# A change to a kernel

A Trainium2 kernel in raw Bass. Each change is traced through the code before it is run; then its result is given, and at the end why.

## The inputs

From the reference program:

~~~python
kernel_name = 'mk_conv_preact_d1_conv_nchw64_bc1bca'
_drawn_inputs = setup_inputs
def setup_inputs(seed: int = 0):
    np.random.seed(seed)
    _w = jnp.asarray
    def _rec_inputs():
        import jax
        import jax.numpy as jnp
        _gk = jax.random.key(seed)
        x = -7.109e-05 + 0.9999 * jax.random.normal(jax.random.fold_in(_gk, 1), (16, 64, 256, 256), jnp.float32)
        return x
    x = _rec_inputs()
    def _L0_conv_setup():
        import jax, jax.numpy as jnp
        import numpy as np
        EPS = 1e-08
        QMAX = 127.0
        def _act_quant(x):
            xc = jnp.clip(x, -8.0, 8.0)
            s = jnp.maximum(jnp.max(jnp.abs(jax.lax.stop_gradient(xc))), EPS) / QMAX
            x_int = jnp.clip(jnp.round(xc / s), -QMAX, QMAX)
            return xc + jax.lax.stop_gradient(x_int * s - xc)
        def _weight_quant(w):
            s = jnp.maximum(jnp.mean(jnp.abs(w), axis=(1, 2, 3), keepdims=True), EPS)
            w_q = jnp.clip(jnp.round(w / s), -1.0, 1.0)
            return w + jax.lax.stop_gradient(w_q * s - w)
        key = jax.random.key(seed)
        k1, k2 = jax.random.split(key)
        x = jax.random.normal(k1, (16, 64, 256, 256), dtype=jnp.float32)
        w = jax.random.normal(k2, (64, 64, 1, 1), dtype=jnp.float32) * np.sqrt(2.0 / 64.0)
        return {'x': x, 'weight': w}
    _L0_conv_all = _L0_conv_setup()
    _L0_conv_in = {k: v for k, v in _L0_conv_all.items() if k in ('weight', )}
    del _L0_conv_all
    return {
        "x": x,
        "L0_conv_weight": _L0_conv_in["weight"],
    }
def setup_inputs(seed=0):
    import zlib
    import numpy as np
    out = dict(_drawn_inputs(seed))
    spreads = {}
    factors = {}
    for name, (base, spread) in spreads.items():
        noise = np.random.default_rng([zlib.crc32(name.encode()), seed]).standard_normal(out[name].shape)
        drawn = base * np.exp(spread * noise) if base else spread * noise
        out[name] = jnp.asarray(drawn.astype(out[name].dtype))
    for name, factor in factors.items():
        out[name] = (out[name] * factor).astype(out[name].dtype)
    return out
~~~

## The kernel

This version passes the check below. Lines that stand in the diff are not repeated here, as marked.

~~~python
from contextlib import ExitStack
import concourse.bass as bass
from concourse import mybir
ALU = mybir.AluOpType
ACT = mybir.ActivationFunctionType
AX_X = mybir.AxisListType.X
F32 = mybir.dt.float32
# ... lines 8 to 43 stand in the diff
            return ctx.enter_context(nc.sbuf_tensor(name, shape, dt))
# ... lines 45 to 97 stand in the diff
        maxed = sem("maxed")
# ... lines 99 to 106 stand in the diff
        peak_spread = sem("peak_spread")
# ... lines 108 to 212 stand in the diff
        def _(dve):
            steps = [0]
            def then(instruction):
                steps[0] += 1
# ... lines 217 to 274 stand in the diff
            nc.vector.tensor_scalar(peak[:, 1:2], peak[:, 0:1], QUANT_EPS * QUANT_EPS, None,
                                    ALU.max).then_inc(peak_kept, 1)
            dve.wait_ge(amax_guess, 1)
            then(nc.vector.reciprocal(amax[:, 1:2], amax[:, 0:1]))
            then(nc.vector.tensor_tensor(amax[:, 2:3], amax[:, 1:2], peak_ps, ALU.mult))
# ... lines 280 to 314 stand in the diff
        @block.tensor
# ... lines 316 to 359 stand in the diff
_OUTS = [((16, 64, 256, 256), 'float32')]
def kernel(**inputs):
    import numpy as _np
    import concourse.bacc as _bacc
    from concourse import mybir as _mybir
    from concourse.bass_utils import run_bass_kernel_spmd as _run
    nc = _bacc.Bacc("TRN2", target_bir_lowering=False, num_devices=1)
    arrays, args = {}, []
    for name in _INS:
        a = _np.ascontiguousarray(inputs[name])
        arrays[f"in_{name}_dram"] = a
        args.append(nc.dram_tensor(f"in_{name}_dram", a.shape, _mybir.dt.from_np(a.dtype), kind="ExternalInput").ap())
    for i, (shape, dtype) in enumerate(_OUTS):
        dt = _mybir.dt.from_np(_np.dtype(dtype))
        args.append(nc.dram_tensor(f"out_{i}_dram", shape, dt, kind="ExternalOutput").ap())
    preact_quant_conv_kernel(nc, *args)
    r = _run(nc, [arrays], core_ids=[0])
    return r.results[0]["out_0_dram"]
~~~

## The check

Each version is built for the chip and then run in the instruction-level simulator with its race detector on. The run must end, and the outputs must be finite and agree with the reference within bounds. A version can fail by a data race, a semaphore race, a deadlock, NaN or inf, wrong values, a read of memory that it has not written, or a refusal by the build. The simulator fills memory that was never written with NaN and refuses most reads of bytes that still belong to an earlier tile. The race detector takes semaphore waits and drains, with what follows from them, as order. Queue order serves between TensorE's matmuls and transposes, except in the row-tile case below; on another engine it does not order a compute instruction's write after an earlier compute instruction's read, whatever the distance. It also counts as data races, when nothing orders them, two engines on one PSUM bank and 32-partition quadrant, reads included; two matmuls from different row tiles of one tiling mode into one bank and quadrant; and two Pool instructions in which different Q7 cores both read or both write the same 16 partitions, the cores being counted from each operand's start partition. A wait on an engine's compute instruction covers its earlier compute instructions. Most reads of SBUF or PSUM bytes last written under another tensor's name are refused, padding included.

## Change 1, to the kernel above

~~~diff
--- before.py
+++ after.py
@@ -8,36 +8,49 @@
 BF16 = mybir.dt.bfloat16
 P = 128
 COLS = 4096
-SLOTS = 8
+HALF = COLS // 2
+KEPT = 4
+RING1 = 7
+RING2 = 8
+SLOTS = RING1 + KEPT
+TURN = 2 * RING1
 BANK = 512
-HALF = COLS // 2
+R = 8
 GROUPS_NORM = 32
 GN_EPS = 1e-5
 QUANT_EPS = 1e-8
 QMAX = 127.0
 CLIP = 8.0
 ROUND = 1.5 * 2**23
-RELOAD_LAG = 3
-PAIRED = 1088
+LAG = 3
+SUM_DVE = BANK
 def preact_quant_conv_kernel(nc: bass.Bass, x: bass.AP, weight: bass.AP, out: bass.AP):
     B, C, H, W = x.shape
     PIX = H * W
     CO = weight.shape[0]
-    assert CO == C and 2 * C == P and P % C == 0
-    group_size = (C // GROUPS_NORM) * PIX
-    GP = group_size // COLS
-    GC = P // GP
-    CHUNKS = B * C * PIX // (P * COLS)
-    TURNS = CHUNKS // SLOTS
+    assert CO == C and 2 * C == P
+    CH_G = C // GROUPS_NORM
+    group_size = CH_G * PIX
+    Q = P // R
+    CLASSES = R // CH_G
+    GP = P // CLASSES
+    CHUNKS = B * C // R
     TILES = B * C // P
     TC = PIX // COLS
-    CH_G = C // GROUPS_NORM
-    KC = P // (CH_G * GC)
-    assert GP == 32 and GC == 4 and CHUNKS == TILES * KC == TILES * TC and TC % SLOTS == 0
-    x_flat = x.rearrange("b c h w -> (b c h w)")
-    x_groups = x_flat.rearrange("(k p f) -> k p f", p=P, f=COLS)
-    x_rows = x_flat.rearrange("(t p c f) -> t c p f", t=TILES, p=P, f=COLS)
-    out_rows = out.rearrange("b c h w -> (b c h w)").rearrange("(t p c f) -> t c p f", t=TILES, p=P, f=COLS)
+    SHORT = (PIX - KEPT * COLS) // Q
+    TURNS = (CHUNKS - TC) // TURN
+    SHIFT = (-(CHUNKS - RING1)) % RING1
+    EARLY = SLOTS + KEPT
+    assert PIX // Q == COLS and TC * R == P and TILES * TC == CHUNKS
+    assert TC + TURNS * TURN == CHUNKS and TURNS == 2 * KEPT and EARLY < TC and TC == 2 * RING2
+    def sum_split(cols):
+        by_pe = {COLS: 5 * BANK, SHORT: 4 * BANK}[cols]
+        return by_pe, cols - by_pe - SUM_DVE
+    x_2d = x.rearrange("b c h w -> (b c) (h w)")
+    x_first = x_2d[0:P, KEPT * COLS:PIX].rearrange("(k r) (q f) -> k q r f", r=R, q=Q)
+    x_groups = x_2d.rearrange("(k r) (q f) -> k q r f", r=R, q=Q)
+    x_rows = x_2d.rearrange("(t p) (c f) -> t c p f", p=P, f=COLS)
+    out_rows = out.rearrange("b c h w -> (b c) (h w)").rearrange("(t p) (c f) -> t c p f", p=P, f=COLS)
     w_rows = weight.rearrange("o i a b -> o (i a b)")
     with ExitStack() as ctx:
         def sb(name, shape, dt=F32):
@@ -45,53 +58,78 @@
         def sem(name):
             return ctx.enter_context(nc.semaphore(name))
         ring = sb("ring", [P, SLOTS, COLS])
-        levels = sb("levels", [P, 2, COLS])
-        rounded = sb("rounded", [P, 2, COLS], BF16)
-        clipped = sb("clipped", [P, 2, COLS], BF16)
-        act_junk = [levels[:, 0, b * HALF:b * HALF + COLS - 2 * PAIRED] for b in range(2)]
-        dve_junk = [levels[:, 1, b * HALF:b * HALF + PAIRED] for b in range(2)]
-        act_sums = sb("act_sums", [P, SLOTS])
-        dve_sums = sb("dve_sums", [P, SLOTS])
+        halves = ring[:, :, :].rearrange("p s (h f) -> p (s h) f", h=2)
+        levels = sb("levels", [P, 2, HALF])
+        ints = sb("ints", [P, 2, HALF], BF16)
+        kept_squares = levels[:, 0, :]
+        act_junk = [ints[:, 0, b * 1024:(b + 1) * 1024] for b in range(2)]
+        dve_junk = [ints[:, 1, b * SUM_DVE:(b + 1) * SUM_DVE] for b in range(2)]
+        pair_junk = ints[:, 1, :]
+        act_sums = sb("act_sums", [P, 2])
+        dve_sums = sb("dve_sums", [P, 2])
+        kept_sums = sb("kept_sums", [P, KEPT])
+        kept_sq_sums = sb("kept_sq_sums", [P, 2 * KEPT])
+        kept_sq_maxs = sb("kept_sq_maxs", [P, 2 * KEPT])
+        kept_row = sb("kept_row", [P, 4])
+        kept_table = sb("kept_table", [P, TC])
         group_stats = sb("group_stats", [P, 2, CHUNKS])
         square_sums = sb("square_sums", [P, CHUNKS])
         square_maxs = sb("square_maxs", [P, CHUNKS])
-        var_eps = sb("var_eps", [P, CHUNKS])
-        std = sb("std", [P, CHUNKS])
-        work = sb("work", [P, 2, CHUNKS])
         largest = sb("largest", [P, 1])
         peak = sb("peak", [1, 2])
         amax = sb("amax", [P, 8])
+        row_stats = sb("row_stats", [P, 2, TILES])
         act_affine = sb("act_affine", [P, 2, TILES])
-        tile_affine = sb("tile_affine", [P, TC // SLOTS, 2, 1])
+        tile_affine = sb("tile_affine", [P, 2, 2, 1])
         out_scale = sb("out_scale", [P, 1])
-        w_wide = sb("w_wide", [P, P])
         w_small = sb("w_small", [P, 4])
-        w_below = sb("w_below", [P, P])
-        w_tern = sb("w_tern", [P, P], BF16)
         w_lhsT = sb("w_lhsT", [P, P], BF16)
         ident = sb("ident", [P, P])
-        ident_bf = sb("ident_bf", [P, P], BF16)
         neg_mean_of = sb("neg_mean_of", [P, P])
         ones_row = sb("ones_row", [1, P])
-        pick = clipped[:, :, :].rearrange("p b n -> p (b n)").bitcast(F32)[:, 0:KC * (P + GC * CH_G)]
+        own_chunk = sb("own_chunk", [P, TC])
+        bench, taken = levels[:, 1, :], [0]
+        def small(cols):
+            taken[0] += cols
+            assert taken[0] <= HALF
+            return bench[:, taken[0] - cols:taken[0]]
+        w_wide = small(P)
+        w_below = small(P)
+        w_tern = small(P // 2).bitcast(BF16)
+        ident_bf = small(P // 2).bitcast(BF16)
+        class_at = small(Q * CLASSES)
+        in_class = small(CLASSES)
+        var_eps = small(CHUNKS)
+        std = small(CHUNKS)
+        work = small(2 * CHUNKS).rearrange("p (s n) -> p s n", s=2)
+        by_row = small(2 * CHUNKS).rearrange("p (s t k) -> p s t k", s=2, t=TILES)
+        kept_work = small(TC)
         product = ctx.enter_context(nc.psum_tensor("product", [P, 2, HALF], F32))
         banks = product[:, :, :].rearrange("p h (b n) -> p (h b) n", n=BANK)
-        means_ps = [banks[:, s, 0:1] for s in range(SLOTS)]
-        w_ps = banks[:, SLOTS - 1, 0:P]
-        var_ps = banks[:, 0, 0:CHUNKS]
-        picked_ps = banks[:, 1, 0:2 * TILES].rearrange("p (s t) -> p s t", s=2)
-        row_ps = banks[0:1, 2, 0:P]
-        peak_ps = banks[:, 3, 0:1]
+        parts_ps = [banks[:, b, 0:SUM_DVE] for b in range(2)]
+        means_ps = [banks[:, 2 + b, 0:1] for b in range(2)]
+        w_ps = banks[:, 4, 0:P]
+        var_ps = banks[:, 5, 0:CHUNKS]
+        row_ps = banks[0:1, 6, 0:P]
+        peak_ps = banks[:, 7, 0:1]
         w_cleared = sem("w_cleared")
         w_loaded = sem("w_loaded")
-        zeroed = sem("zeroed")
+        filled = sem("filled")
+        masked = sem("masked")
+        masks_ready = sem("masks_ready")
         consts_ready = sem("consts_ready")
         w_tern_ready = sem("w_tern_ready")
         w_transposed = sem("w_transposed")
         w_lhsT_ready = sem("w_lhsT_ready")
-        loaded = [sem(f"loaded{s}") for s in range(SLOTS)]
+        kept_loaded = [sem(f"kept_loaded{c}") for c in range(KEPT)]
+        kept_summed = sem("kept_summed")
+        kept_means = sem("kept_means")
+        kept_squared = sem("kept_squared")
+        kept_merged = sem("kept_merged")
+        grouped = [sem(f"grouped{s}") for s in range(RING1)]
         act_summed = sem("act_summed")
         dve_summed = sem("dve_summed")
+        part_made = sem("part_made")
         mean_made = sem("mean_made")
         mean_kept = sem("mean_kept")
         squared = sem("squared")
@@ -99,8 +137,6 @@
         var_made = sem("var_made")
         var_kept = sem("var_kept")
         std_guess = sem("std_guess")
-        rstd_kept = sem("rstd_kept")
-        picked = sem("picked")
         rows_maxed = sem("rows_maxed")
         row_turned = sem("row_turned")
         peak_kept = sem("peak_kept")
@@ -108,105 +144,165 @@
         amax_guess = sem("amax_guess")
         quant_ready = sem("quant_ready")
         vec_step = sem("vec_step")
+        loaded = [sem(f"loaded{s}") for s in range(SLOTS)]
         tile_affine_set = sem("tile_affine_set")
         scaled = sem("scaled")
         round_done = sem("round_done")
         clip_done = sem("clip_done")
         multiplied = sem("multiplied")
         combined = sem("combined")
+        kept_stored = [sem(f"kept_stored{c}") for c in range(KEPT)]
         stored = [sem(f"stored{s}") for s in range(SLOTS)]
+        def slot1(i):
+            return (i + SHIFT) % RING1
+        def loads1(i, t):
+            first = [k for k in range(RING1) if slot1(k) == slot1(i)][0]
+            return t * (16 * TURN // RING1) + 16 * ((i - first) // RING1 + 1)
+        def cols1(i):
+            return SHORT if i < TC else COLS
+        def slot2(t, c):
+            if isinstance(t, int) and t == 0 and c < EARLY:
+                return RING1 + c if c < KEPT else c - KEPT
+            return (c - EARLY + TC) % RING2
+        def uses2(t, c):
+            if isinstance(t, int) and t == 0 and c < EARLY:
+                return 1
+            return t * (TC // RING2) + ((c - EARLY) // RING2 + 2)
         block = ctx.enter_context(nc.Block())
         @block.sync
         def _(sp):
+            for c in range(KEPT):
+                sp.dma_start(ring[:, RING1 + c, :], x_rows[0, c]).then_inc(kept_loaded[c], 16)
+            def load1(i, t):
+                s = slot1(i)
+                k = t * TURN + i
+                src = x_first[i] if i < TC else x_groups[k]
+                if i >= RING1:
+                    sp.wait_ge(maxed, t * TURN + (i - RING1 + 1))
+                sp.dma_start(ring[:, s, 0:cols1(i)], src).then_inc(grouped[s], 16)
+            for i in range(TC):
+                load1(i, 0)
+            with sp.Fori(0, TURNS) as t:
+                for i in range(TC, TC + TURN):
+                    load1(i, t)
+            def load2(t, c):
+                s = slot2(t, c)
+                src = x_rows[t, c]
+                sp.dma_start(ring[:, s, :], src).then_inc(loaded[s], 16)
+            for c in range(KEPT, KEPT + RING1):
+                sp.wait_ge(maxed, CHUNKS - RING1 + c - KEPT + 1)
+                load2(0, c)
+            def row_tile(t):
+                static = t if isinstance(t, int) else 2
+                for c in range(TC):
+                    s = slot2(t, c)
+                    sp.wait_ge(combined, t * (2 * TC) + 2 * (c + 1))
+                    done = kept_stored[c] if isinstance(t, int) and t == 0 and c < KEPT else stored[s]
+                    sp.dma_start(out_rows[t, c], ring[:, s, :]).then_inc(done, 16)
+                    n = static * TC + c - LAG
+                    if n < 0 or SLOTS <= n < EARLY:
+                        continue
+                    m = n + (SLOTS if n < SLOTS else RING2)
+                    if m >= CHUNKS:
+                        continue
+                    ahead = m - static * TC
+                    to_t, to_c = t + ahead // TC, ahead % TC
+                    if m < EARLY:
+                        sp.wait_ge(kept_stored[m - SLOTS], 16)
+                    else:
+                        sp.wait_ge(stored[slot2(to_t, to_c)], 16 * (uses2(to_t, to_c) - 1))
+                    load2(to_t, to_c)
+            for t in range(2):
+                row_tile(t)
+            with sp.Fori(2, TILES - 1) as t:
+                row_tile(t)
+            row_tile(TILES - 1)
+            for c in range(KEPT):
+                sp.wait_ge(kept_stored[c], 16)
             for s in range(SLOTS):
-                sp.dma_start(ring[:, s, :], x_groups[s]).then_inc(loaded[s], 16)
-            with sp.Fori(1, TURNS) as turn:
-                for s in range(SLOTS):
-                    sp.wait_ge(maxed, turn * SLOTS + (s - SLOTS + 1))
-                    sp.dma_start(ring[:, s, :], x_groups[turn * SLOTS + s]).then_inc(loaded[s], 16)
-            for s in range(SLOTS):
-                sp.wait_ge(maxed, CHUNKS - SLOTS + s + 1)
-                sp.dma_start(ring[:, s, :], x_rows[0, s]).then_inc(loaded[s], 16)
-            def row_tile(t, first=False, last=False):
-                for c in range(TC):
-                    s = c % SLOTS
-                    sp.wait_ge(combined, t * (2 * TC) + 2 * (c + 1))
-                    sp.dma_start(out_rows[t, c], ring[:, s, :]).then_inc(stored[s], 16)
-                    n = c - RELOAD_LAG + SLOTS
-                    if (first and n < SLOTS) or (last and n >= TC):
-                        continue
-                    s = n % SLOTS
-                    sp.wait_ge(stored[s], t * (16 * TC // SLOTS) + 16 * (n // SLOTS))
-                    src = x_rows[t, n] if n < TC else x_rows[t + 1, n - TC]
-                    sp.dma_start(ring[:, s, :], src).then_inc(loaded[s], 16)
-            row_tile(0, first=True)
-            with sp.Fori(1, TILES - 1) as t:
-                row_tile(t)
-            row_tile(TILES - 1, last=True)
-            for s in range(SLOTS):
-                sp.wait_ge(stored[s], 16 * CHUNKS // SLOTS)
+                last = max(n for n in range(KEPT, CHUNKS) if slot2(n // TC, n % TC) == s)
+                sp.wait_ge(stored[s], 16 * uses2(last // TC, last % TC))
         @block.gpsimd
         def _(pool):
-            pool.memset(w_wide[:, :], 0.0).then_inc(w_cleared, 1)
-            pool.memset(ident[:, :], 0.0).then_inc(zeroed, 1)
-            pool.memset(ident_bf[:, :], 0.0).then_inc(zeroed, 1)
-            pool.memset(pick, 0.0).then_inc(zeroed, 1)
-            pool.wait_ge(zeroed, 3)
-            for m in (ident, ident_bf):
-                pool.affine_select(out=m[:, :], in_=m[:, :], compare_op=ALU.not_equal, fill=1.0, base=0,
+            pool.memset(w_wide, 0.0).then_inc(w_cleared, 1)
+            pool.memset(own_chunk[:, :], 1.0).then_inc(filled, 1)
+            pool.memset(class_at, 1.0).then_inc(filled, 1)
+            pool.memset(ident[:, :], 0.0).then_inc(filled, 1)
+            pool.memset(ident_bf, 0.0).then_inc(filled, 1)
+            pool.wait_ge(filled, 4)
+            per_class = class_at.rearrange("p (q j) -> p q j", j=CLASSES)
+            tables = [(own_chunk[:, :], [[R, TC]], R), (per_class, [[R, Q], [CH_G, CLASSES]], CH_G)]
+            for table, steps, width in tables:
+                pool.affine_select(out=table, in_=table, compare_op=ALU.is_ge, fill=0.0, base=0,
+                                   pattern=[[-a, n] for a, n in steps], channel_multiplier=1).then_inc(masked, 1)
+            pool.wait_ge(masked, 2)
+            for table, steps, width in tables:
+                pool.affine_select(out=table, in_=table, compare_op=ALU.is_ge, fill=0.0, base=width - 1,
+                                   pattern=steps, channel_multiplier=-1).then_inc(masks_ready, 1)
+            for m in (ident[:, :], ident_bf):
+                pool.affine_select(out=m, in_=m, compare_op=ALU.not_equal, fill=1.0, base=0,
                                    pattern=[[-1, P]], channel_multiplier=1).then_inc(consts_ready, 1)
-            step = P + CH_G * GC
-            spots = pick.rearrange("p (k n) -> p k n", n=step)[:, :, 0:CH_G * GC]
-            spots = spots.rearrange("p k (j e) -> p k j e", e=CH_G)
-            pool.affine_select(out=spots, in_=spots, compare_op=ALU.not_equal, fill=1.0, base=0,
-                               pattern=[[0, KC], [-GP, GC], [0, CH_G]], channel_multiplier=1).then_inc(consts_ready, 1)
-        CONSTS = 2 + 1 + 1 + GC
+        CONSTS = 2 + 2
         @block.scalar
         def _(act):
             act.wait_ge(w_cleared, 1)
             for b in range(2):
                 rows = slice(b * C, (b + 1) * C)
                 act.dma_start(w_wide[rows, rows], w_rows).then_inc(w_loaded, 16)
-            def row_sums(s, loads):
-                act.wait_ge(loaded[s], loads)
-                nc.scalar.activation(act_junk[s % 2], ring[:, s, 2 * PAIRED:COLS], ACT.Copy,
-                                     accum_out=act_sums[:, s:s + 1]).then_inc(act_summed, 1)
-            def squares(s, k):
+            def sums(i, t):
+                cols, share = cols1(i), sum_split(cols1(i))[1]
+                act.wait_ge(grouped[slot1(i)], loads1(i, t))
+                nc.scalar.activation(act_junk[i % 2][:, 0:share], ring[:, slot1(i), cols - share:cols], ACT.Copy,
+                                     accum_out=act_sums[:, i % 2:i % 2 + 1]).then_inc(act_summed, 1)
+            def squares(i, t):
+                k = t * TURN + i
+                chunk = ring[:, slot1(i), 0:cols1(i)]
                 act.wait_ge(mean_kept, k + 1)
-                nc.scalar.activation(ring[:, s, :], ring[:, s, :], ACT.Square,
-                                     bias=group_stats[:, 0, bass.ds(k, 1)],
+                nc.scalar.activation(chunk, chunk, ACT.Square, bias=group_stats[:, 0, bass.ds(k, 1)],
                                      accum_out=square_sums[:, bass.ds(k, 1)]).then_inc(squared, 1)
-            row_sums(0, 16)
-            def turn_of_ring(turn, last=False):
-                for s in range(SLOTS):
-                    if s + 1 < SLOTS:
-                        row_sums(s + 1, turn * 16 + 16)
-                    elif not last:
-                        row_sums(0, turn * 16 + 32)
-                    squares(s, turn * SLOTS + s)
-            with act.Fori(0, TURNS - 1) as turn:
-                turn_of_ring(turn)
-            turn_of_ring(TURNS - 1, last=True)
+            def squares_of_kept(t):
+                act.wait_ge(kept_means, 1)
+                nc.scalar.activation(kept_squares, halves[:, bass.ds(t + 2 * RING1, 1), :], ACT.Square,
+                                     bias=kept_row[:, 1:2],
+                                     accum_out=kept_sq_sums[:, bass.ds(t, 1)]).then_inc(kept_squared, 1)
+            def turn(t, last=False):
+                for i in range(TC, TC + TURN):
+                    if not (last and i + 1 == TC + TURN):
+                        sums(i + 1, t)
+                    squares(i, t)
+                    if i == TC + 1:
+                        squares_of_kept(t)
+            sums(0, 0)
+            for i in range(TC):
+                sums(i + 1, 0)
+                squares(i, 0)
+            with act.Fori(0, TURNS - 1) as t:
+                turn(t)
+            turn(TURNS - 1, last=True)
             act.wait_ge(var_kept, 1)
-            nc.scalar.activation(std[:, :], var_eps[:, :], ACT.Sqrt).then_inc(std_guess, 1)
+            nc.scalar.activation(std, var_eps, ACT.Sqrt).then_inc(std_guess, 1)
             act.wait_ge(peak_spread, 1)
             nc.scalar.activation(amax[:, 0:1], peak_ps, ACT.Sqrt).then_inc(amax_guess, 1)
             act.wait_ge(quant_ready, 1)
-            def row_tile(t, first=False):
+            def row_tile(t):
                 for c in range(TC):
-                    h = c // SLOTS
-                    if c % SLOTS == 0:
-                        nc.scalar.activation(tile_affine[:, h, :, :], act_affine[:, :, bass.ds(t, 1)],
+                    a = c // RING2
+                    if c % RING2 == 0:
+                        nc.scalar.activation(tile_affine[:, a, :, :], act_affine[:, :, bass.ds(t, 1)],
                                              ACT.Copy).then_inc(tile_affine_set, 1)
-                        act.wait_ge(tile_affine_set, t * (TC // SLOTS) + (h + 1))
-                    s = c % SLOTS
-                    act.wait_ge(loaded[s], t * (16 * TC // SLOTS) + 16 * (TURNS + c // SLOTS + 1))
-                    if not (first and c < 2):
-                        act.wait_ge(round_done, t * TC + (c - 1))
-                    nc.scalar.activation(levels[:, c % 2, :], ring[:, s, :], ACT.Identity,
-                                         bias=tile_affine[:, h, 1, :],
-                                         scale=tile_affine[:, h, 0, :]).then_inc(scaled, 1)
-            row_tile(0, first=True)
+                        act.wait_ge(tile_affine_set, t * 2 + (a + 1))
+                    s = slot2(t, c)
+                    if isinstance(t, int) and t == 0 and c < KEPT:
+                        act.wait_ge(kept_loaded[c], 16)
+                    else:
+                        act.wait_ge(loaded[s], 16 * uses2(t, c))
+                    for h in range(2):
+                        if not (isinstance(t, int) and t == 0 and c == 0):
+                            act.wait_ge(round_done, t * (2 * TC) + (2 * c + h - 1))
+                        nc.scalar.activation(levels[:, h, :], halves[:, 2 * s + h, :], ACT.Identity,
+                                             bias=tile_affine[:, a, 1, :],
+                                             scale=tile_affine[:, a, 0, :]).then_inc(scaled, 1)
+            row_tile(0)
             with act.Fori(1, TILES) as t:
                 row_tile(t)
         @block.vector
@@ -217,58 +313,100 @@
                 instruction.then_inc(vec_step, 1)
                 dve.wait_ge(vec_step, steps[0])
             nc.vector.memset(ones_row[:, :], 1.0).then_inc(consts_ready, 1)
-            then(nc.vector.memset(neg_mean_of[:, :], 0.0))
-            for g in range(GC):
-                rows = slice(g * GP, (g + 1) * GP)
-                nc.vector.memset(neg_mean_of[rows, rows], -1.0 / group_size).then_inc(consts_ready, 1)
+            dve.wait_ge(masks_ready, 2)
+            then(nc.vector.tensor_reduce(in_class, class_at.rearrange("p (q j) -> p j q", j=CLASSES), AX_X, ALU.add))
+            nc.vector.tensor_scalar(neg_mean_of[:, :].rearrange("p (q j e) -> p q j e", q=Q, j=CLASSES),
+                                    in_class.rearrange("p (q j e) -> p q j e", q=1, e=1)
+                                    .broadcast_to([P, Q, CLASSES, CH_G]),
+                                    -1.0 / group_size, None, ALU.mult).then_inc(consts_ready, 1)
             dve.wait_ge(w_loaded, 32)
-            then(nc.vector.tensor_reduce(w_small[:, 0:1], w_wide[:, :], AX_X, ALU.add,
-                                         apply_absolute_value=True))
+            then(nc.vector.tensor_reduce(w_small[:, 0:1], w_wide, AX_X, ALU.add, apply_absolute_value=True))
             then(nc.vector.tensor_scalar(w_small[:, 1:2], w_small[:, 0:1], 1.0 / C, QUANT_EPS, ALU.mult, ALU.max))
             then(nc.vector.tensor_scalar(w_small[:, 2:3], w_small[:, 1:2], 0.5, None, ALU.mult))
             then(nc.vector.tensor_scalar(w_small[:, 3:4], w_small[:, 1:2], -0.5, None, ALU.mult))
-            then(nc.vector.tensor_scalar(w_below[:, :], w_wide[:, :], w_small[:, 3:4], None, ALU.is_lt))
-            nc.vector.scalar_tensor_tensor(w_tern[:, :], w_wide[:, :], w_small[:, 2:3], w_below[:, :],
+            then(nc.vector.tensor_scalar(w_below, w_wide, w_small[:, 3:4], None, ALU.is_lt))
+            nc.vector.scalar_tensor_tensor(w_tern, w_wide, w_small[:, 2:3], w_below,
                                            ALU.is_gt, ALU.subtract).then_inc(w_tern_ready, 1)
             dve.wait_ge(w_transposed, 1)
             nc.vector.tensor_copy(w_lhsT[:, :], w_ps).then_inc(w_lhsT_ready, 1)
-            def row_sums(s, loads):
-                dve.wait_ge(loaded[s], loads)
-                nc.vector.scalar_tensor_tensor(dve_junk[s % 2], ring[:, s, 0:PAIRED], 0.0, ring[:, s, PAIRED:2 * PAIRED],
-                                               ALU.add, ALU.add,
-                                               accum_out=dve_sums[:, s:s + 1]).then_inc(dve_summed, 1)
-            def keep_mean(s, k):
+            for c in range(KEPT):
+                dve.wait_ge(kept_loaded[c], 16)
+                then(nc.vector.scalar_tensor_tensor(pair_junk, halves[:, 2 * (RING1 + c), :], 0.0,
+                                                    halves[:, 2 * (RING1 + c) + 1, :], ALU.add, ALU.add,
+                                                    accum_out=kept_sums[:, c:c + 1]))
+            then(nc.vector.tensor_reduce(kept_row[:, 0:1], kept_sums[:, :], AX_X, ALU.add))
+            nc.vector.tensor_scalar(kept_table[:, :], own_chunk[:, :], kept_row[:, 0:1], None,
+                                    ALU.mult).then_inc(kept_summed, 1)
+            def sums(i, t):
+                by_pe = sum_split(cols1(i))[0]
+                dve.wait_ge(part_made, t * TURN + (i + 1))
+                nc.vector.scalar_tensor_tensor(dve_junk[i % 2], parts_ps[i % 2], -float(group_size // GP),
+                                               ring[:, slot1(i), by_pe:by_pe + SUM_DVE], ALU.mult, ALU.add,
+                                               accum_out=dve_sums[:, i % 2:i % 2 + 1]).then_inc(dve_summed, 1)
+            def keep_mean(i, t):
+                k = t * TURN + i
                 dve.wait_ge(mean_made, k + 1)
-                nc.vector.tensor_copy(group_stats[:, 0, bass.ds(k, 1)], means_ps[s]).then_inc(mean_kept, 1)
-            def maxima(s, k):
+                nc.vector.tensor_copy(group_stats[:, 0, bass.ds(k, 1)], means_ps[i % 2]).then_inc(mean_kept, 1)
+            def maxima(i, t):
+                k = t * TURN + i
                 dve.wait_ge(squared, k + 1)
-                nc.vector.tensor_reduce(square_maxs[:, bass.ds(k, 1)], ring[:, s, :], AX_X, ALU.max).then_inc(maxed, 1)
-            row_sums(0, 16)
-            row_sums(1, 16)
+                nc.vector.tensor_reduce(square_maxs[:, bass.ds(k, 1)], ring[:, slot1(i), 0:cols1(i)], AX_X,
+                                        ALU.max).then_inc(maxed, 1)
+            def maxima_of_kept(t):
+                dve.wait_ge(kept_squared, t + 1)
+                return nc.vector.tensor_reduce(kept_sq_maxs[:, bass.ds(t, 1)], kept_squares, AX_X, ALU.max)
+            def merge_kept():
+                then(nc.vector.tensor_reduce(kept_row[:, 2:3], kept_sq_sums[:, :], AX_X, ALU.add))
+                nc.vector.scalar_tensor_tensor(square_sums[:, 0:TC], own_chunk[:, :], kept_row[:, 2:3],
+                                               square_sums[:, 0:TC], ALU.mult, ALU.add).then_inc(kept_merged, 1)
+                then(nc.vector.tensor_reduce(kept_row[:, 3:4], kept_sq_maxs[:, :], AX_X, ALU.max))
+                then(nc.vector.scalar_tensor_tensor(square_maxs[:, 0:TC], own_chunk[:, :], kept_row[:, 3:4],
+                                                    square_maxs[:, 0:TC], ALU.mult, ALU.max))
+            def turn(t, last=False):
+                for i in range(TC, TC + TURN):
+                    if not (last and i + 2 >= TC + TURN):
+                        sums(i + 2, t)
+                    if not (last and i + 1 >= TC + TURN):
+                        keep_mean(i + 1, t)
+                    else:
+                        dve.wait_ge(var_made, 1)
+                        nc.vector.tensor_scalar(var_eps, var_ps, -1.0, GN_EPS,
+                                                ALU.mult, ALU.add).then_inc(var_kept, 1)
+                    maxima(i, t)
+                    if i == TC + 1:
+                        if last:
+                            then(maxima_of_kept(t))
+                            merge_kept()
+                        else:
+                            maxima_of_kept(t)
+            sums(0, 0)
+            sums(1, 0)
             keep_mean(0, 0)
-            def turn_of_ring(turn, last=False):
-                for s in range(SLOTS):
-                    k = turn * SLOTS + s
-                    if not (last and s + 2 >= SLOTS):
-                        row_sums((s + 2) % SLOTS, turn * 16 + 16 * (1 + (s + 2) // SLOTS))
-                    if not (last and s + 1 >= SLOTS):
-                        keep_mean((s + 1) % SLOTS, k + 1)
-                    maxima(s, k)
-            with dve.Fori(0, TURNS - 1) as turn:
-                turn_of_ring(turn)
-            turn_of_ring(TURNS - 1, last=True)
+            for i in range(TC):
+                sums(i + 2, 0)
+                keep_mean(i + 1, 0)
+                maxima(i, 0)
+            dve.wait_ge(mean_kept, TC)
+            then(nc.vector.tensor_tensor(kept_work, own_chunk[:, :], group_stats[:, 0, 0:TC], ALU.mult))
+            nc.vector.tensor_reduce(kept_row[:, 1:2], kept_work, AX_X, ALU.add).then_inc(kept_means, 1)
+            with dve.Fori(0, TURNS - 1) as t:
+                turn(t)
+            turn(TURNS - 1, last=True)
             half_rstd = group_stats[:, 1, :]
-            dve.wait_ge(var_made, 1)
-            nc.vector.tensor_scalar(var_eps[:, :], var_ps, -1.0, GN_EPS, ALU.mult, ALU.add).then_inc(var_kept, 1)
             dve.wait_ge(std_guess, 1)
-            then(nc.vector.reciprocal(work[:, 0, :], std[:, :]))
-            then(nc.vector.tensor_tensor(work[:, 1, :], work[:, 0, :], var_eps[:, :], ALU.mult))
-            then(nc.vector.tensor_tensor(work[:, 0, :], work[:, 1, :], std[:, :], ALU.add))
-            nc.vector.reciprocal(half_rstd, work[:, 0, :]).then_inc(rstd_kept, 1)
-            dve.wait_ge(rstd_kept, 1)
+            then(nc.vector.reciprocal(work[:, 0, :], std))
+            then(nc.vector.tensor_tensor(work[:, 1, :], work[:, 0, :], var_eps, ALU.mult))
+            then(nc.vector.tensor_tensor(work[:, 0, :], work[:, 1, :], std, ALU.add))
+            then(nc.vector.reciprocal(half_rstd, work[:, 0, :]))
+            dve.wait_ge(maxed, CHUNKS)
             then(nc.vector.tensor_tensor(work[:, 0, :], square_maxs[:, :], half_rstd, ALU.mult))
             then(nc.vector.tensor_tensor(work[:, 1, :], work[:, 0, :], half_rstd, ALU.mult))
             nc.vector.tensor_reduce(largest[:, :], work[:, 1, :], AX_X, ALU.max).then_inc(rows_maxed, 1)
+            own = own_chunk[:, :].rearrange("p (t k) -> p t k", t=1).broadcast_to([P, TILES, TC])
+            stats = group_stats[:, :, :].rearrange("p s (t k) -> p s t k", k=TC)
+            for i in range(2):
+                then(nc.vector.tensor_tensor(by_row[:, i, :, :], stats[:, i, :, :], own, ALU.mult))
+            then(nc.vector.tensor_reduce(row_stats[:, :, :], by_row, AX_X, ALU.add))
             dve.wait_ge(row_turned, 1)
             then(nc.vector.tensor_reduce(peak[:, 0:1], row_ps, AX_X, ALU.max))
             then(nc.vector.tensor_scalar(peak[:, 0:1], peak[:, 0:1], 4.0, CLIP * CLIP, ALU.mult, ALU.min))
@@ -280,35 +418,32 @@
             then(nc.vector.tensor_tensor(amax[:, 3:4], amax[:, 2:3], amax[:, 0:1], ALU.add))
             then(nc.vector.reciprocal(amax[:, 4:5], amax[:, 3:4]))
             then(nc.vector.tensor_scalar(amax[:, 5:6], amax[:, 4:5], 4.0 * QMAX, None, ALU.mult))
-            dve.wait_ge(picked, 1)
-            then(nc.vector.tensor_scalar(act_affine[:, 0, :], picked_ps[:, 1, :], amax[:, 5:6], None, ALU.mult))
-            then(nc.vector.tensor_tensor(act_affine[:, 1, :], act_affine[:, 0, :], picked_ps[:, 0, :], ALU.mult))
+            then(nc.vector.tensor_scalar(act_affine[:, 0, :], row_stats[:, 1, :], amax[:, 5:6], None, ALU.mult))
+            then(nc.vector.tensor_tensor(act_affine[:, 1, :], act_affine[:, 0, :], row_stats[:, 0, :], ALU.mult))
             nc.vector.tensor_scalar(out_scale[:, :], amax[:, 3:4], 0.5 / QMAX, w_small[:, 1:2],
                                     ALU.mult, ALU.mult).then_inc(quant_ready, 1)
             dve.wait_ge(quant_ready, 1)
-            def quantise(b, k, first=False):
-                dve.wait_ge(scaled, k + 1)
-                nc.vector.tensor_scalar(rounded[:, b, :], levels[:, b, :], ROUND, -ROUND,
+            def quantise(h, u):
+                dve.wait_ge(scaled, u + 1)
+                nc.vector.tensor_scalar(ints[:, h, :], levels[:, h, :], ROUND, -ROUND,
                                         ALU.add, ALU.add).then_inc(round_done, 1)
-                dve.wait_ge(round_done, k + 1)
-                if not first:
-                    dve.wait_ge(multiplied, k * 2 - 2)
-                nc.vector.tensor_scalar(clipped[:, b, :], rounded[:, b, :], QMAX, -QMAX,
+                dve.wait_ge(round_done, u + 1)
+                nc.vector.tensor_scalar(ints[:, h, :], ints[:, h, :], QMAX, -QMAX,
                                         ALU.min, ALU.max).then_inc(clip_done, 1)
-            def combine(s, k):
-                for h in range(2):
-                    cols = slice(h * HALF, (h + 1) * HALF)
-                    dve.wait_ge(multiplied, k * 2 + h + 1)
-                    nc.vector.scalar_tensor_tensor(ring[:, s, cols], product[:, h, :], out_scale[:, :],
-                                                   ring[:, s, cols], ALU.mult, ALU.add).then_inc(combined, 1)
-            quantise(0, 0, first=True)
-            def row_tile(t, first=False, last=False):
+            def combine(s, h, u):
+                dve.wait_ge(multiplied, u + 1)
+                part = halves[:, 2 * s + h, :]
+                nc.vector.scalar_tensor_tensor(part, product[:, h, :], out_scale[:, :], part,
+                                               ALU.mult, ALU.add).then_inc(combined, 1)
+            quantise(0, 0)
+            def row_tile(t, last=False):
                 for c in range(TC):
-                    k = t * TC + c
-                    if not (last and c + 1 == TC):
-                        quantise((c + 1) % 2, k + 1, first=first and c < 1)
-                    combine(c % SLOTS, k)
-            row_tile(0, first=True)
+                    for h in range(2):
+                        u = t * (2 * TC) + (2 * c + h)
+                        if not (last and c + 1 == TC and h == 1):
+                            quantise(1 - h, u + 1)
+                        combine(slot2(t, c), h, u)
+            row_tile(0)
             with dve.Fori(1, TILES - 1) as t:
                 row_tile(t)
             row_tile(TILES - 1, last=True)
@@ -316,44 +451,58 @@
         def _(pe):
             pe.wait_ge(consts_ready, CONSTS)
             pe.wait_ge(w_tern_ready, 1)
-            pe.matmul(w_ps, w_tern[:, :], ident_bf[:, :], start=True, stop=True).then_inc(w_transposed, 1)
-            def mean(s, k):
-                out_col = means_ps[s]
-                pe.wait_ge(act_summed, k + 1)
-                pe.matmul(out_col, neg_mean_of[:, :], act_sums[:, s:s + 1], start=True, stop=False)
-                pe.wait_ge(dve_summed, k + 1)
-                pe.matmul(out_col, neg_mean_of[:, :], dve_sums[:, s:s + 1],
+            pe.matmul(w_ps, w_tern, ident_bf, start=True, stop=True).then_inc(w_transposed, 1)
+            def part(i, t):
+                by_pe = sum_split(cols1(i))[0]
+                pe.wait_ge(grouped[slot1(i)], loads1(i, t))
+                for n in range(by_pe // BANK):
+                    mm = pe.matmul(parts_ps[i % 2], neg_mean_of[:, :], ring[:, slot1(i), n * BANK:(n + 1) * BANK],
+                                   start=(n == 0), stop=(n + 1 == by_pe // BANK))
+                mm.then_inc(part_made, 1)
+            def mean(i, t):
+                pe.wait_ge(dve_summed, t * TURN + (i + 1))
+                pe.matmul(means_ps[i % 2], neg_mean_of[:, :], dve_sums[:, i % 2:i % 2 + 1], start=True, stop=False)
+                if i < TC:
+                    if i == 0:
+                        pe.wait_ge(kept_summed, 1)
+                    pe.matmul(means_ps[i % 2], neg_mean_of[:, :], kept_table[:, i:i + 1], start=False, stop=False)
+                pe.wait_ge(act_summed, t * TURN + (i + 1))
+                pe.matmul(means_ps[i % 2], neg_mean_of[:, :], act_sums[:, i % 2:i % 2 + 1],
                           start=False, stop=True).then_inc(mean_made, 1)
-            with pe.Fori(0, TURNS) as turn:
-                for s in range(SLOTS):
-                    mean(s, turn * SLOTS + s)
+            def turn(t, last=False):
+                for i in range(TC, TC + TURN):
+                    mean(i, t)
+                    if not (last and i + 2 >= TC + TURN):
+                        part(i + 2, t)
+            part(0, 0)
+            part(1, 0)
+            for i in range(TC):
+                mean(i, 0)
+                part(i + 2, 0)
+            with pe.Fori(0, TURNS - 1) as t:
+                turn(t)
+            turn(TURNS - 1, last=True)
+            pe.wait_ge(kept_merged, 1)
             pe.wait_ge(squared, CHUNKS)
             pe.matmul(var_ps, neg_mean_of[:, :], square_sums[:, :], start=True, stop=True).then_inc(var_made, 1)
-            pe.wait_ge(rstd_kept, 1)
-            stats = group_stats[:, :, :].rearrange("p s (t k) -> p s t k", k=KC)
-            for k in range(KC):
-                mm = pe.matmul(picked_ps, pick[:, k * P:(k + 1) * P], stats[:, :, :, k],
-                               start=(k == 0), stop=(k == KC - 1))
-            mm.then_inc(picked, 1)
             pe.wait_ge(rows_maxed, 1)
             pe.matmul(row_ps, largest[:, :], ident[:, :], start=True, stop=True).then_inc(row_turned, 1)
             pe.wait_ge(peak_kept, 1)
             pe.matmul(peak_ps, ones_row[:, :], peak[:, 1:2], start=True, stop=True).then_inc(peak_spread, 1)
             pe.wait_ge(w_lhsT_ready, 1)
             pe.wait_ge(quant_ready, 1)
-            def row_tile(t, first=False):
+            def row_tile(t):
                 for c in range(TC):
-                    k = t * TC + c
-                    pe.wait_ge(clip_done, k + 1)
                     for h in range(2):
-                        if not (first and c == 0):
-                            pe.wait_ge(combined, k * 2 + (h - 1))
+                        u = t * (2 * TC) + (2 * c + h)
+                        pe.wait_ge(clip_done, u + 1)
+                        if not (isinstance(t, int) and t == 0 and c == 0):
+                            pe.wait_ge(combined, u - 1)
                         for n in range(HALF // BANK):
-                            col = h * HALF + n * BANK
                             mm = pe.matmul(product[:, h, n * BANK:(n + 1) * BANK], w_lhsT[:, :],
-                                           clipped[:, c % 2, col:col + BANK], start=True, stop=True)
+                                           ints[:, h, n * BANK:(n + 1) * BANK], start=True, stop=True)
                         mm.then_inc(multiplied, 1)
-            row_tile(0, first=True)
+            row_tile(0)
             with pe.Fori(1, TILES) as t:
                 row_tile(t)
 _INS = ['x', 'L0_conv_weight']
~~~

### Trace

1. The diff, hunk by hunk.
 - Constants: RING1=7, RING2=8, KEPT=4, SLOTS=11, TURN=14, R=8, LAG=3. Shapes become CHUNKS=128, TILES=8, TC=16, Q=16, SHORT=3072, TURNS=8, SHIFT=5, EARLY=15.
 - Buffers: `ring` has 11 slots. `levels` and `ints` are half size; constants and scratch lie in `levels[:, 1, :]`, junk in `ints`. PSUM: `parts_ps` banks 0-1, `means_ps` 2-3, `w_ps` 4, `var_ps` 5, `row_ps` 6, `peak_ps` 7.
 - Semaphores: `kept_*`, `grouped`, `part_made`, `filled`, `masked`, `masks_ready` and `kept_stored` are new; `rstd_kept`, `picked` and `zeroed` go.
 - SP: kept loads, phase 1 ring of 7, phase 2 ring by `slot2`/`uses2`.
 - Pool: masks. ACT, DVE, PE: split sums, kept chunks, half-chunk quantisation.

2. Space, in bytes per partition. `ring` 11*16384=180224, `levels` 16384, `ints` 8192: 204800. `group_stats` 1024, the two square tables 1024, `neg_mean_of`, `ident` and `ones_row` 1536, `w_lhsT` 256, `kept_table`, `own_chunk`, `row_stats` and `act_affine` 256: 208896. The small ones add 192: 209088. The Trainium skill's SBUF page gives about 208 KiB usable, 212992. It fits, with about 3,700 left for padding. The bench takes 128+128+64+64+64+4+128+128+256+256+16=1236 of 2048 columns.

3. Masks. `affine_select` keeps p-8k>=0, then 7-p+8k>=0, so `own_chunk[p,k]` is 1 for k=p//8. `class_at` keeps 0<=p-8q-2j<=1, so `in_class[p,j]` marks j=(p%8)//2. `filled` reaches 4 from four memsets, `masked` 2, `masks_ready` 2. `consts_ready` gets two from Pool and two from DVE: CONSTS=4. Closed by those counts.

4. Do the split sums give the mean? PE makes -1/131072 times class sums per column; `-float(group_size // GP)` is -4096, so each of 32 partitions carries 1/32 of the class sum, and the second matmul adds them. For 4096 columns PE takes 2560, DVE 512, ACT 1024; for 3072, 2048, 512 and 512. Kept columns enter chunks 0..15 through `kept_table`, masked by row. The means agree. The stats return to rows through `by_row`, with k=p//8.

5. Are the two-deep PSUM and sum buffers safe? `part(i+2)` rewrites bank i%2 after `mean(i)`, which waits `dve_summed` i+1. `mean(i+2)` waits `dve_summed` i+3, and `sums(i+2)` stands after `keep_mean(i)` on DVE, so that wait covers the read. `act_sums` is rewritten by `sums(i+2)` after `squares(i)` waited `mean_kept` i+1, hence `mean_made`. In-place squares follow every reader by the same chain.

6. Phase 1 ring. `slot1(k)=(k+5)%7`; load i waits `maxed` for chunk i-7. `loads1(30,t)`=32t+80 and `loads1(16,t+1)`=32(t+1)+48, equal. On the last turn k=7*14+29=127. DVE waits `var_made` before `maxima(29)`; PE needs `squared` 128 and `kept_merged`, both available without that maximum. No cycle. `kept_squares` is rewritten only after `mean_kept` of a later chunk, which follows `maxima_of_kept`.

7. `x_groups[k]` is [16, 8, 4096] against a destination [128, 4096]. The element order agrees (p=8q+r), the last dim is contiguous, and partitions stay in dim 0 of the SBUF side. Whether the builder accepts unequal ranks with equal counts is not shown by a printed line; no rule cited refuses it.

8. Phase 2 slots, with n=16t+c. n=0..3 are in slots 7..10. n=4..14 are in slots 0..10 by `c - KEPT`. From n=15 on the slot is (n+1)%8: n=15 in 0, 16 in 1, ..., 21 in 6, 22 in 7, 23 in 0. SP preloads n=4..10 after `maxed` 122..128; chunk 121+j sits in slot j, so those waits match.

9. Are all n from 11 loaded? The reload uses `n = static * TC + c - LAG`, skips under `if n < 0 or SLOTS <= n < EARLY`, and sets `m = n + (SLOTS if n < SLOTS else RING2)`.
 - t=0, c=3: n=0, m=11, slot 7, waits `kept_stored[0]`.
 - c=6: n=3, m=14, slot 10.
 - c=7: n=4, m=15, slot 0, waits `stored[0]` 16.
 - c=13: n=10, m=21, slot 6.
 - c=14 and 15: n=11 and 12, skipped. t=1, c=0 and 1: n=13 and 14, skipped.
 - t=1, c=2: n=15, m=23, slot 0.
 So m runs 11..21, then 23 and up. Does anything load m=22? It could come from 11+11 or from 14+8; both lie inside 11<=n<15, hence skipped. The preload stops at 10. No other `load2` call exists.

10. Who consumes n=22? That is t=1, c=6. On ACT, `slot2` gives (6-15+16)%8=7 and `uses2` gives 1*2+((6-15)//8+2)=2+(-2+2)=2. The line `act.wait_ge(loaded[s], 16 * uses2(t, c))` is therefore `loaded[7]`>=32. `loaded[7]` has 16, from m=11. Could a later load lift it? The next load into slot 7 is m=30, issued at n=22, t=1, c=9 on SP. It waits `stored[7]` 16*(3-1)=32, and SP meets before it, at c=6, `sp.wait_ge(combined, t * (2 * TC) + 2 * (c + 1))`=46.

11. Following that: `combined` 45 and 46 need `multiplied` for u=44 and 45, which need `clip_done`, which needs `scaled` 45 and 46, which come from the ACT halves of n=22. ACT waits on `loaded[7]`, DVE on `scaled`, PE on `clip_done`, SP on `combined`. `kept_loaded` does not feed `loaded[7]`. No DMA in flight can add the missing 16.

12. Can anything fail before that? Phase 2 up to n=21: `ints` half h is rewritten by `quantise(u+2)` after `combine(u)` waited `multiplied` u+1. `levels` half h waits `round_done` u-1. `product` half h waits `combined` u-1, and its four banks are distinct from the other half's. The bench in `levels[:, 1, :]` is last used before `quant_ready`. `tile_affine` is rewritten after `round_done` waits that cover the old readers. These close.

13. Weighing: the missing load of row chunk 22 is met on every schedule and stops all four engines at tile 1, c=6. No race or wrong operand was found earlier. The remaining doubt is the builder's view of step 7. The forecast is a hang, with ACT on `loaded[7]` at 16 wanting 32.

Verdict before the run: it deadlocks (chance of passing: 3 in 100).

### Result

The version deadlocked.

~~~text
DeadlockException: Deadlock detected!
simulate(): machine quiescent with 8 timeline(s) still parked — deadlock:
  Core 0: DVE waits for ACT, ACT waits for SP, SP waits for DVE.
  The program has branches, so an instruction said to be still to come may never run.
  Core 0: DVE is stuck at I-2018 (TensorScalarPtr, kernel.py:428): scaled (Sem153) is 44 and must be >= 45. ACT I-1077 (Activation, kernel.py:302) adds 1 on each pass of its loop, and ACT is stuck in that loop at I-1127; 31 more instructions would add to it.
  Core 0: ACT is stuck at I-1127 (RegisterAlu, just before kernel.py:302): loaded7 (Sem148) is 16 and must be >= 32. SP I-317 (DMACopy, kernel.py:191) would add 16, but comes 9 instructions after I-299, where SP is stuck; 4 more instructions would add to it.
  Core 0: SP is stuck at I-299 (DMACopy, kernel.py:201): combined (Sem157) is 43 and must be >= 44. DVE I-1934 (TensorScalarPtr, kernel.py:436) adds 1 on each pass of its loop, and DVE is stuck in that loop at I-2018; 63 more instructions would add to it.
  Core 0: PL is stuck at I-3344 (EventSemaphore, just after kernel.py:243): barrier_Pool_Activation_PE_DVE_SP_gather (Sem96) is 0 and must be >= 4. SP I-3341 (Drain) would add 1, but comes 134 instructions after I-299, where SP is stuck; 3 more instructions would add to it.
  Core 0: PE is stuck at I-3171 (EventSemaphore, just before kernel.py:502): clip_done (Sem155) is 44 and must be >= 45. DVE I-1930 (TensorSca
~~~

## Trying a fix

Step 9 found it: n=11 is skipped, so row chunk 22 is never loaded, and ACT holds `loaded7` at 16 wanting 32. SP stops at `combined` 43 wanting 44, before step 10's 46, because DVE quantises u=44 (`scaled` 45) before combining u=43.

~~~diff
--- before.py
+++ after.py
@@ -201,7 +201,7 @@
                     sp.dma_start(out_rows[t, c], ring[:, s, :]).then_inc(done, 16)
                     n = static * TC + c - LAG
-                    if n < 0 or SLOTS <= n < EARLY:
+                    if n < 0 or SLOTS < n < EARLY:
                         continue
-                    m = n + (SLOTS if n < SLOTS else RING2)
+                    m = n + (SLOTS if n <= SLOTS else RING2)
                     if m >= CHUNKS:
                         continue
~~~

At t=0, c=14, n=11 now gives m=22, slot 7. `uses2` is 2, so SP waits `stored[7]` 16, which the store of n=11 supplies; the load lifts `loaded[7]` to 32. Only n=12 to 14 stay skipped, whose slots 8 to 10 retire. Later, m=23 onwards and the final counts agree. No space is added. The remaining risk is a wrong value or race that the hang hid. Chance of passing: 91 in 100.

The patched version passed the check.

The run confirms that issuing the missing load ends the hang and that no race or wrong value was hidden behind it in the simulator; the patched version was not run on a chip. It cures the fault, adds one transfer with its wait on slot 7, and gives up no part of the change. "Only n=12 to 14 stay skipped" is too narrow: n<0 and m>=128 load nothing either.

## Why change 1 failed

The rule: where a reload names the next chunk as the current one plus a distance, the distances must reach every later chunk exactly once. Two hold here, `SLOTS` before the switch and `RING2` after it. n=11 is the last chunk whose slot is reused at distance 11, so both the skip and the choice of distance must place it with the chunks before it. Without the skip alone, 11+8 would name chunk 19 again.

Before the change one distance served throughout, `n = c - RELOAD_LAG + SLOTS`, with skips for chunks that the preload had brought and past the end; no switch could leave a gap. A chip would hang too (not run): the Trainium skill's page "Debugging Trainium Hangs" lists unsatisfiable semaphore waits as a cause.

The trace in hindsight. The forecast was right. Step 9 decided it by listing m as "11..21, then 23 and up", and step 10 turned the gap into an unmet wait. Step 13 is false where it says "stops all four engines at tile 1, c=6". ACT and PE stop there, but DVE is still in the c=5, h=1 trip and SP waits at c=5. The deadlocked run already settled step 7's doubt about the builder, since it got past the build. The passing run bears out the closures of steps 5, 6 and 12 for the patched version.

To carry over. When a ring's prologue uses a different slot map and reuse distance from its steady state, list every chunk index that the load rule produces across the switch and check that none is missing. Then compare each consumer's semaphore target with the loads actually issued to that slot.
